# A change to a kernel

A Trainium2 kernel in raw Bass for eight cores. Each change is traced through the code before it is run; then its result is given, and at the end why.

## The inputs

The reference program's inputs, by name, type and shape, before any split over the cores:

~~~text
x: float32 [4, 512, 512]
ctx_2048: float32 [4, 512, 512]
L0_attn_Wq: float32 [512, 512]
L0_attn_bq: float32 [512]
L0_attn_Wk: float32 [512, 512]
L0_attn_bk: float32 [512]
L0_attn_Wv: float32 [512, 512]
L0_attn_bv: float32 [512]
L0_attn_Wo: float32 [512, 512]
L0_attn_bo: float32 [512]
L0_ffn_gate_w: float32 [2816, 512]
L0_ffn_down_w: float32 [512, 1408]
L0_ffn_gate_norm_w: float32 [512]
L0_ffn_down_norm_w: float32 [1408]
L1_attn_W_qkv: float32 [512, 6144]
L1_attn_conv_w: float32 [6144, 1, 4]
L1_attn_W_z: float32 [512, 2048]
L1_attn_W_b: float32 [512, 16]
L1_attn_W_a: float32 [512, 16]
L1_attn_dt_bias: float32 [16]
L1_attn_A_log: float32 [16]
L1_attn_norm_weight: float32 [128]
L1_attn_W_out: float32 [2048, 512]
L1_xattn_Wh: float32 [4, 128, 128]
L1_xattn_wg_w: float32 [512, 512]
L1_xattn_wo_w: float32 [512, 512]
L1_xattn_gn_gamma: float32 [512]
L1_xattn_gn_beta: float32 [512]
L1_ffn_Wc: float32 [1024, 512]
L1_ffn_temperature: float32 []
L1_ffn_genes: float32 [1024, 64]
L1_ffn_Wd: float32 [512, 64]
L1_ffn_Wu: float32 [512, 64]
L1_ffn_norm_w: float32 [512]
L1_ffn_scale: float32 []
~~~

## The kernel

This version passes the check below. Parts that the changes do not touch are left out, as marked.

~~~python
from contextlib import ExitStack
import numpy as np
import concourse.bass as bass
from concourse import mybir
F32 = mybir.dt.float32
BF16 = mybir.dt.bfloat16
ALU = mybir.AluOpType
ACT = mybir.ActivationFunctionType
AX = mybir.AxisListType
P = 128
CORES = 8
B, SEQ, D = 4, 512, 512
OWN = SEQ // CORES
OWN_TILES = B * OWN // P
KT = D // P
TPB = SEQ // P
TILES = B * TPB
# ... lines 18 to 29 left out
    def step(self, name):
        self.last = (self.last + 1) % len(self.names)
        assert self.names[self.last] == name, (self.names[self.last], name)
        return self.sem, 1
# ... lines 34 to 41 left out
def linear_attention(nc, A, x_tok, squares, columns, psum):
    FIRST_BANK = 6
    with ExitStack() as ctx:
        def sb(name, shape, dt=F32):
            return ctx.enter_context(nc.sbuf_tensor("la_" + name, shape, dt))
# ... lines 47 to 57 left out
        std, rstd = sb("std", [P, TPB]), sb("rstd", [P, TPB])
# ... lines 59 to 66 left out
        act_did = Steps(sem("act_did"), each("q_relu", KT)[1:] + each("k_relu", TPB) + each("z_eps", KT) + each("std", TPB))
# ... lines 68 to 156 left out
        def _(act):
# ... lines 158 to 172 left out
            for b in range(0, B):
# ... lines 174 to 189 left out
                for j in range(TPB):
                    act.wait_ge(*dve_did.now(b, f"moments{j}"))
                    act.activation(std[:, j:j + 1], moments[:, j, 1:2], ACT.Sqrt,
                                   bias=columns[:, V_LN_EPS:V_LN_EPS + 1]).then_inc(*act_did.step(f"std{j}"))
# ... lines 194 to 211 left out
        def _(dve):
            dve.sem_inc(*dve_did.start())
            dve.wait_ge(rows_in, 96)
            for b in range(0, B):
# ... lines 216 to 226 left out
                for n in range(KT // 2):
                    dve.wait_ge(*pe_did.now(b, f"kv{n}"))
                    both = psum[4 + n][:, 0:2 * (P + 1)].rearrange("p (j e) -> p j e", e=P + 1)
                    for name, dst, src in (("kv", kv, both[:, :, 0:P]), ("ksum", ksum, both[:, :, P:P + 1].to_broadcast([P, 2, P]))):
# ... lines 231 to 248 left out
                for j in range(TPB):
                    dve.wait_ge(*act_did.now(b, f"std{j}"))
                    dve.reciprocal(rstd[:, j:j + 1], std[:, j:j + 1]).then_inc(*dve_did.step(f"rstd{j}"))
# ... lines 252 to 259 left out
def cross_attention(nc, A, x_tok, squares, columns, psum, raw, raw_in, w_tern, w_mean, inv_rms):
    G = P // 64
    with ExitStack() as ctx:
        def sb(name, shape, dt=F32):
            return ctx.enter_context(nc.sbuf_tensor("xa_" + name, shape, dt))
# ... lines 265 to 269 left out
        all_moments, std, rstd = sb("all_moments", [P, TILES, 2]), sb("std", [P, TILES]), sb("rstd", [P, TILES])
# ... lines 271 to 285 left out
        act_norm = Steps(sem("act_norm"), ["std"] + each("square", LN_TILES) + ["rms"])
        dve_norm = Steps(sem("dve_norm"), ["rstd"] + each("norm", LN_TILES))
        _, N, WIDTH = w_tern.shape
        parts = ((0, KT), (KT, N))
# ... lines 290 to 298 left out
        def has(t):
            return 0 <= t < TILES
# ... lines 301 to 331 left out
        def _(pe):
# ... lines 333 to 370 left out
            def weight_totals(t):
                pe.wait_ge(*mixed_did.before(t, "did"))
                pe.wait_ge(*act_sum.now(0, f"sum{N - 1}"))
                for k, (a, b) in enumerate(parts):
# ... lines 375 to 403 left out
        def _(act):
# ... lines 405 to 426 left out
            def deviations(k):
                some = slice(k * LN_TILES, (k + 1) * LN_TILES)
                act.wait_ge(*stats_did.now((k + 1) * LN_TILES - 1, "kept"))
                act.activation(std[:, some].unsqueeze(2), all_moments[:, some, 1:2], ACT.Sqrt,
                               bias=columns[:, V_LN_EPS:V_LN_EPS + 1]).then_inc(*act_norm.step("std"))
            def square(k, j):
                n = k * LN_TILES + j
                act.wait_ge(*dve_norm.now(k, f"norm{j}"))
                act.wait_ge(*(act_norm.now(k, f"square{j - 1}") if j else act_norm.before(k, f"square{LN_TILES - 1}")))
                act.activation(squared[:, :], x_tok[:, n, :], ACT.Square, accum_out=square_sum[:, n:n + 1]) \
                    .then_inc(*act_norm.step(f"square{j}"))
            def root_mean_squares(k):
                some = slice(k * LN_TILES, (k + 1) * LN_TILES)
                act.wait_ge(*act_norm.now(k, f"square{LN_TILES - 1}"))
                act.activation(rms[:, some], square_sum[:, some], ACT.Sqrt, scale=1.0 / D,
                               bias=columns[:, V_RMS_EPS:V_RMS_EPS + 1]).then_inc(*act_norm.step("rms"))
            for t in range(-1, TILES):
# ... lines 444 to 459 left out
                if has(t) and k >= 0 and step == 0:
                    if k:
                        for j in range(2, LN_TILES):
                            square(k - 1, j)
                        root_mean_squares(k - 1)
                    deviations(k)
                elif has(t) and k >= 0 and step == 2:
                    for j in range(2):
                        square(k, j)
            last = TILES // LN_TILES - 1
            for j in range(2, LN_TILES):
                square(last - 1, j)
            root_mean_squares(last - 1)
            deviations(last)
            for j in range(LN_TILES):
                square(last, j)
            root_mean_squares(last)
        @block.vector
        def _(dve):
# ... lines 479 to 509 left out
            def weight_means():
                dve.wait_ge(*pe_tern.now(0, "total"))
                for k, (a, b) in enumerate(parts):
# ... lines 513 to 524 left out
                dve.tensor_scalar(raw[:, n, :], raw[:, n, :], 1.0, ROUND, ALU.min, ALU.add).then_inc(*dve_tern.step(f"high{n}"))
            def inverse_deviations(k):
                some = slice(k * LN_TILES, (k + 1) * LN_TILES)
                dve.wait_ge(*act_norm.now(k, "std"))
                dve.reciprocal(rstd[:, some], std[:, some]).then_inc(*dve_norm.step("rstd"))
            def normalise(k, j):
                n = k * LN_TILES + j
                dve.wait_ge(*dve_norm.now(k, "rstd"))
                dve.tensor_scalar(x_tok[:, n, :], x_tok[:, n, :], all_moments[:, n, 0:1], rstd[:, n:n + 1],
                                  ALU.subtract, ALU.mult).then_inc(*dve_norm.step(f"norm{j}"))
            for t in range(-1, TILES):
                if has(t + 1):
                    maxima(t + 1, 0)
                if has(t):
                    inverses(t)
                if has(t - 1):
                    normalised_mix(t - 1)
                if has(t):
                    copy(t, 0)
                if has(t + 1):
                    maxima(t + 1, 1)
                if has(t):
                    copy(t, 1)
                if has(t + 1):
                    maxima(t + 1, 2)
                if has(t):
                    copy(t, 2)
                if has(t + 1):
                    maxima(t + 1, 3)
                if has(t):
                    if t == MEANS:
                        weight_means()
                    copy(t, 3)
                if has(t - 1):
                    statistics(t - 1)
                if FIRST_LOW <= t < FIRST_LOW + N:
                    clip_weights(t - FIRST_LOW)
                k, step = divmod(t - LN_TILES - 2, LN_TILES)
                if has(t) and k >= 0 and step == 0:
                    inverse_deviations(k)
                    for j in range(2):
                        normalise(k, j)
                elif has(t) and k >= 0 and step == 1:
                    for j in range(2, LN_TILES):
                        normalise(k, j)
            normalised_mix(TILES - 1)
            statistics(TILES - 1)
            last = TILES // LN_TILES - 1
            inverse_deviations(last)
            for j in range(LN_TILES):
                normalise(last, j)
            dve.wait_ge(*act_norm.now(last, "rms"))
            dve.reciprocal(inv_rms[:, :], rms[:, :])
def ternary_ffn(nc, A, x_tok, squares, columns, psum, w_tern, w_mean, inv_rms):
    INTER = A["down_t"].shape[0]
    IT = INTER // P
    CHUNK = INTER // 4
    S = 2
    with ExitStack() as ctx:
        def sb(name, shape, dt=F32):
            return ctx.enter_context(nc.sbuf_tensor("tf_" + name, shape, dt))
        gate_norm, down_norm = sb("gate_norm", [P, D]), sb("down_norm", [P, INTER])
        ident, live = sb("ident", [P, P], BF16), sb("live", [P, TILES])
        xn, xq = [sb(f"xn{s}", [P, D]) for s in range(S)], [sb(f"xq{s}", [P, D], BF16) for s in range(S)]
        xq_t = [sb(f"xq_t{s}", [P, KT, P], BF16) for s in range(S)]
        tanh = [sb(f"tanh{k}", [P, CHUNK]) for k in range(2)]
        h, square = [[sb(f"h{s}{d}", [P, INTER]) for s in range(S)] for d in range(2)], sb("square", [P, INTER])
        hq = [sb(f"hq{s}", [P, INTER], BF16) for s in range(S)]
        hq_t = [sb(f"hq_t{s}", [P, IT, P], BF16) for s in range(S)]
        all_moments, std, rstd = sb("all_moments", [P, TILES, 2]), sb("std", [P, TILES]), sb("rstd", [P, TILES])
        DVE_TILES, shift = 10, sb("shift", [P, TILES])
        small = [sb(f"small{s}", [P, 20]) for s in range(S)]
        (AM1, Q1, F1, SS2, SD2, R2, AM2, Q2, F2) = range(9)
        HALVES = ((9, 10), (11, 12))
        stats, moments = sb("stats", [P, S, 6]), sb("moments", [P, S, 2])
        def col(s, k):
            return small[s][:, k:k + 1]
        def gate_w(c, up, k):
            return w_tern[:, c, up * INTER + k * CHUNK:up * INTER + (k + 1) * CHUNK]
        down_w = w_tern[:, KT:, :].rearrange("p a b -> p (a b)")
        def sem(name):
            return ctx.enter_context(nc.semaphore("tf_" + name))
        norms_in, ident_ready, std_did, rstd_did, shift_did = (sem(n) for n in ("norms_in", "ident_ready", "std_did", "rstd_did", "shift_did"))
        PAIRS = TILES // S
        def both(*names):
            return [f"{n}{s}" for n in names for s in range(S)]
        def parts(*names):
            return [f"{n}{s}{k}" for s in range(S) for k in range(4) for n in names]
# ... lines 613 to 619 stand in the diff
            ("dve_gate", parts("gated", "h")),
            ("dve_output", [f"{n}{s}" for s in range(S) for n in ("max", "rms", "scale", "back")] + both("hq_t")
             + [f"{n}{s}" for s in range(S) for n in ("res", "stats", "moments", "kept")])))
        pool_gate = Steps(sem("pool_gate"), both("hn"))
        block = ctx.enter_context(nc.Block())
        def has(i):
            return 0 <= i < PAIRS
        @block.sync
        def _(sp):
            sp.dma_start(gate_norm[:, :], A["gate_norm"].partition_broadcast(P)).then_inc(norms_in, 16)
            sp.dma_start(down_norm[:, :], A["down_norm"].partition_broadcast(P)).then_inc(norms_in, 16)
            sp.dma_start(live[:, :], A["live"]).then_inc(norms_in, 16)
        @block.gpsimd
        def _(pool):
            pool.sem_inc(*pool_gate.start())
            pool.wait_ge(norms_in, 48)
            def weighted_product(i, s):
                pool.wait_ge(*act_gate.now(i, f"square{s}"))
                pool.tensor_tensor(h[i % 2][s][:, :], h[i % 2][s][:, :], down_norm[:, :], ALU.mult).then_inc(*pool_gate.step(f"hn{s}"))
            for i in range(PAIRS):
                for s in range(S):
                    weighted_product(i, s)
        @block.tensor
        def _(pe):
            for e in (pe_input, pe_gate, pe_output):
                pe.sem_inc(*e.start())
            pe.wait_ge(ident_ready, 1)
            def turn_input(i, s):
                pe.wait_ge(*act_input.now(i, f"xq{s}"))
                pe.wait_ge(*(act_input.now(i, "xq_t0") if s else dve_output.now(i - 2, f"hq_t{S - 1}")))
                for c in range(KT):
                    mm = pe.transpose(psum[4][:, 0:KT * P // 2].bitcast(BF16)[:, c * P:(c + 1) * P],
                                      xq[s][:, c * P:(c + 1) * P], ident[:, :])
                mm.then_inc(*pe_input.step(f"turn{s}"))
            def gate_and_up(i, s, k):
                pe.wait_ge(*act_input.now(i, f"xq_t{s}"))
                pe.wait_ge(*(dve_gate.now(i, f"h{s if k > 1 else 0}{(k + 2) % 4}") if s or k > 1
                             else dve_gate.now(i - 1, f"h{S - 1}{k + 2}")))
                for up in range(2):
                    for c in range(KT):
                        mm = pe.matmul(psum[k % 2 * 2 + up][:, 0:CHUNK], xq_t[s][:, c, :],
                                       gate_w(c, up, k), start=c == 0, stop=c == KT - 1)
                mm.then_inc(*pe_gate.step(f"up{s}{k}"))
            def turn_product(i, s):
                pe.wait_ge(*act_output.now(i, f"hq{s}"))
                pe.wait_ge(*(dve_output.now(i, "hq_t0") if s else act_input.now(min(i + 1, PAIRS - 1), f"xq_t{S - 1}")))
                for c in range(8):
                    mm = pe.transpose(psum[4][:, :].bitcast(BF16)[:, c * P:(c + 1) * P],
                                      hq[s][:, c * P:(c + 1) * P], ident[:, :])
                mm.then_inc(*pe_output.step(f"turn{s}a"))
                pe.wait_ge(*(act_output.now(i, "hq_t0") if s else act_output.now(i - 1, f"hq_t{S - 1}")))
                for c in range(8, IT):
                    mm = pe.transpose(psum[5][:, 0:(IT - 8) * P // 2].bitcast(BF16)[:, (c - 8) * P:(c - 7) * P],
                                      hq[s][:, c * P:(c + 1) * P], ident[:, :])
                mm.then_inc(*pe_output.step(f"turn{s}b"))
            def down(i, s):
                pe.wait_ge(*dve_output.now(i, f"hq_t{s}"))
                pe.wait_ge(*act_output.now(i, f"hq_t{s}"))
                pe.wait_ge(*dve_output.now(i - 1, f"res{s}"))
                for c in range(IT):
                    mm = pe.matmul(psum[6 + s][:, :], hq_t[s][:, c, :], down_w[:, c * D:(c + 1) * D],
                                   start=c == 0, stop=c == IT - 1)
                mm.then_inc(*pe_output.step(f"down{s}"))
            for s in range(S):
                turn_input(0, s)
            for i in range(-1, PAIRS):
                def gate(s, *which):
                    if has(i + 1):
                        for k in which:
                            gate_and_up(i + 1, s, k)
                gate(0, 0, 1, 2)
                if has(i):
                    turn_product(i, 0)
                gate(0, 3)
                gate(1, 0)
                if has(i):
# ... lines 696 to 707 stand in the diff
                act.sem_inc(*e.start())
            act.activation(ident[:, :], squares[:, C_IDENT, :], ACT.Copy).then_inc(ident_ready, 1)
            def round_input(i, s):
                act.wait_ge(*dve_input.now(i, f"scale{s}"))
                act.activation(xn[s][:, :], xn[s][:, :], ACT.Identity, scale=col(s, Q1),
                               bias=columns[:, V_ROUND:V_ROUND + 1]).then_inc(*act_input.step(f"round{s}"))
            def quantised_input(i, s):
                act.wait_ge(*pe_input.now(i - 1, f"turn{s}"))
                act.wait_ge(*act_input.now(i, f"round{s}"))
                act.activation(xq[s][:, :], xn[s][:, :], ACT.Identity,
                               bias=columns[:, V_MROUND:V_MROUND + 1]).then_inc(*act_input.step(f"xq{s}"))
            def turned_input(i, s):
                act.wait_ge(*pe_input.now(i, f"turn{s}"))
                act.activation(xq_t[s][:, :, :], psum[4][:, 0:KT * P // 2].bitcast(BF16).rearrange("p (c n) -> p c n", n=P),
                               ACT.Copy).then_inc(*act_input.step(f"xq_t{s}"))
            def tanh_gate(i, s, k):
                act.wait_ge(*(dve_gate.now(i, f"h{s if k > 1 else 0}{(k + 2) % 4}") if s or k > 1
                              else dve_gate.now(i - 1, f"h{S - 1}{k + 2}")))
                act.wait_ge(*pe_gate.now(i, f"up{s}{k}"))
                act.activation(tanh[k % 2][:, :], psum[k % 2 * 2][:, 0:CHUNK], ACT.Tanh,
                               scale=col(s, HALVES[i % 2][0])).then_inc(*act_gate.step(f"tanh{s}{k}"))
            def square_sum(i, s):
                act.wait_ge(*dve_gate.now(i, f"h{s}3"))
                act.wait_ge(*dve_output.now(i - 1, f"rms{s}"))
                act.activation(square[:, :], h[i % 2][s][:, :], ACT.Square, accum_out=col(s, SS2)) \
                    .then_inc(*act_gate.step(f"square{s}"))
            def std_product(i, s):
                act.wait_ge(*act_gate.now(i, f"square{s}"))
                act.activation(col(s, SD2), col(s, SS2), ACT.Sqrt, scale=1.0 / INTER,
                               bias=columns[:, V_RMS_EPS:V_RMS_EPS + 1]).then_inc(*act_gate.step(f"std{s}"))
            def round_product(i, s):
                act.wait_ge(*dve_output.now(i, f"scale{s}"))
                act.activation(h[i % 2][s][:, :], h[i % 2][s][:, :], ACT.Identity, scale=col(s, Q2),
                               bias=columns[:, V_ROUND:V_ROUND + 1]).then_inc(*act_output.step(f"round{s}"))
            def quantised_product(i, s):
                act.wait_ge(*pe_output.now(i - 1, f"turn{s}b"))
                act.wait_ge(*act_output.now(i, f"round{s}"))
                act.activation(hq[s][:, :], h[i % 2][s][:, :], ACT.Identity,
                               bias=columns[:, V_MROUND:V_MROUND + 1]).then_inc(*act_output.step(f"hq{s}"))
            def turned_product(i, s):
                act.wait_ge(*pe_output.now(i - 1, f"down{s}"))
# ... lines 749 to 757 stand in the diff
                        step(i + 1, *args)
# ... lines 759 to 789 stand in the diff
            act.wait_ge(shift_did, 1)
            for t in range(DVE_TILES, TILES):
                act.activation(x_tok[:, t, :], x_tok[:, t, :], ACT.Identity, scale=rstd[:, t:t + 1], bias=shift[:, t:t + 1])
        @block.vector
        def _(dve):
            for e in (dve_input, dve_gate, dve_output):
                dve.sem_inc(*e.start())
            dve.wait_ge(norms_in, 48)
            def scaled_input(i, s):
                t = i * S + s
                dve.wait_ge(*act_input.now(i - 1, f"xq{s}"))
                dve.scalar_tensor_tensor(xn[s][:, :], x_tok[:, t, :], inv_rms[:, t:t + 1], gate_norm[:, :], ALU.mult, ALU.mult) \
                    .then_inc(*dve_input.step(f"xn{s}"))
                dve.wait_ge(*dve_input.now(i, f"xn{s}"))
                dve.tensor_reduce(col(s, AM1), xn[s][:, :], AX.X, ALU.max, apply_absolute_value=True) \
                    .then_inc(*dve_input.step(f"max{s}"))
                dve.drain()
                dve.tensor_scalar(col(s, F1), col(s, AM1), 1e-5, 1.0 / 127.0, ALU.max, ALU.mult)
                dve.drain()
                dve.reciprocal(col(s, Q1), col(s, F1)).then_inc(*dve_input.step(f"scale{s}"))
                half, half2 = HALVES[i % 2]
                dve.tensor_scalar(col(s, half), col(s, F1), w_mean[:, 0:1], 0.5, ALU.mult, ALU.mult)
                dve.drain()
                dve.tensor_scalar(col(s, half2), col(s, half), col(s, half), 2.0, ALU.mult, ALU.mult) \
                    .then_inc(*dve_input.step(f"half{s}"))
            def gated_product(i, s, k):
                gate, up = psum[k % 2 * 2][:, 0:CHUNK], psum[k % 2 * 2 + 1][:, 0:CHUNK]
                dve.wait_ge(*act_gate.now(i, f"tanh{s}{k}"))
                dve.scalar_tensor_tensor(tanh[k % 2][:, :], tanh[k % 2][:, :], 1.0, gate, ALU.add, ALU.mult) \
                    .then_inc(*dve_gate.step(f"gated{s}{k}"))
                dve.wait_ge(*act_output.now(i - 2, f"hq{s}"))
                dve.wait_ge(*dve_gate.now(i, f"gated{s}{k}"))
                dve.scalar_tensor_tensor(h[i % 2][s][:, k * CHUNK:(k + 1) * CHUNK], tanh[k % 2][:, :],
                                         col(s, HALVES[i % 2][1]), up, ALU.mult, ALU.mult).then_inc(*dve_gate.step(f"h{s}{k}"))
            def product_scales(i, s):
                dve.wait_ge(*pool_gate.now(i, f"hn{s}"))
                dve.tensor_reduce(col(s, AM2), h[i % 2][s][:, :], AX.X, ALU.max, apply_absolute_value=True) \
                    .then_inc(*dve_output.step(f"max{s}"))
                dve.wait_ge(*act_gate.now(i, f"std{s}"))
                dve.reciprocal(col(s, R2), col(s, SD2)).then_inc(*dve_output.step(f"rms{s}"))
                dve.wait_ge(*dve_output.now(i, f"rms{s}"))
                dve.tensor_scalar(col(s, AM2), col(s, AM2), col(s, R2), 1e-5, ALU.mult, ALU.max)
                dve.drain()
                dve.tensor_scalar(col(s, AM2), col(s, AM2), 1.0 / 127.0, None, ALU.mult)
                dve.drain()
                dve.reciprocal(col(s, Q2), col(s, AM2))
                dve.drain()
                dve.tensor_scalar(col(s, Q2), col(s, Q2), col(s, R2), None, ALU.mult).then_inc(*dve_output.step(f"scale{s}"))
                dve.tensor_scalar(col(s, F2), col(s, AM2), w_mean[:, 1:2], None, ALU.mult) \
                    .then_inc(*dve_output.step(f"back{s}"))
            def turned_product(i, s):
                dve.wait_ge(*pe_output.now(i - 1, f"down{s}"))
                dve.wait_ge(*pe_output.now(i, f"turn{s}a"))
                dve.tensor_copy(hq_t[s][:, 0:8, :], psum[4][:, :].bitcast(BF16)
                                .rearrange("p (c n) -> p c n", n=P)).then_inc(*dve_output.step(f"hq_t{s}"))
            def sums(i, s):
                t = i * S + s
                dve.wait_ge(*dve_output.now(i, f"back{s}"))
                dve.wait_ge(*pe_output.now(i, f"down{s}"))
                dve.scalar_tensor_tensor(x_tok[:, t, :], psum[6 + s][:, :], col(s, F2), x_tok[:, t, :], ALU.mult, ALU.add) \
                    .then_inc(*dve_output.step(f"res{s}"))
                dve.wait_ge(*dve_output.now(i, f"res{s}"))
                dve.bn_stats(stats[:, s, :], x_tok[:, t, :]).then_inc(*dve_output.step(f"stats{s}"))
                dve.wait_ge(*dve_output.now(i, f"stats{s}"))
                dve.bn_aggr(moments[:, s, :], stats[:, s, :]).then_inc(*dve_output.step(f"moments{s}"))
                dve.wait_ge(*dve_output.now(i, f"moments{s}"))
                dve.tensor_copy(all_moments[:, t:t + 1, :], moments[:, s:s + 1, :]).then_inc(*dve_output.step(f"kept{s}"))
            for s in range(S):
                scaled_input(0, s)
            for i in range(-1, PAIRS):
                def gate(s, *which):
                    if has(i + 1):
                        for k in which:
                            gated_product(i + 1, s, k)
                def output(step, s):
                    if has(i):
                        step(i, s)
# ... lines 867 to 887 stand in the diff
            dve.wait_ge(norms_in, 48)
            dve.tensor_tensor(rstd[:, :], rstd[:, :], live[:, :], ALU.mult).then_inc(rstd_did, 1)
            dve.wait_ge(rstd_did, 2)
            dve.scalar_tensor_tensor(shift[:, :].unsqueeze(2), all_moments[:, :, 0:1], -1.0, rstd[:, :].unsqueeze(2),
                                     ALU.mult, ALU.mult).then_inc(shift_did, 1)
            for t in range(DVE_TILES):
                dve.tensor_scalar(x_tok[:, t, :], x_tok[:, t, :], all_moments[:, t, 0:1], rstd[:, t:t + 1],
                                  ALU.subtract, ALU.mult)
def delta_attention(nc, A, x_tok, x_own, squares, columns, psum, later):
    H, C, S, TAPS, HP = 16, TPB, 2, 4, P // 2
    PAIRS = H * B // S
    Q, K, V, Z = range(4)
    HALO = OWN + TAPS - 1
    Z0 = 2 ** FIRST_LEVEL
    NB = P // Z0
    BLOCKS = S * NB * S * C
    grams = nc.dram_tensor("da_grams", (S, NB, S * C, Z0, Z0), F32, kind="Internal").ap()
    inverses = nc.dram_tensor("da_inverses", (S, NB, S * C, Z0, Z0), F32, kind="Internal").ap()
    sums_dram = nc.dram_tensor("da_decay_sums", (H, TILES, P), F32, kind="Internal").ap()
    KEYS, TOKENS, VALUES, GRAMS, SCALES, HEADS = 5, 5, 4, 4, 8, 3
    SOLVED = 3
    with ExitStack() as outer:
        x_t = outer.enter_context(nc.sbuf_tensor("da_x_t", [P, KT, B, SEQ], F32))
        sum_q = outer.enter_context(nc.sbuf_tensor("da_sum_q", [P, OWN_TILES, H], F32))
        sum_o = outer.enter_context(nc.sbuf_tensor("da_sum_o", [P, OWN_TILES, H], F32))
        norm_col = outer.enter_context(nc.sbuf_tensor("da_norm_col", [P, 1], F32))
        w_out_in = outer.enter_context(nc.semaphore("da_w_out_in"))
        o_own = x_tok[:, 0:TILES // 2, :].rearrange("p t d -> p (t d)").rearrange("p (a h n) -> p a h n", a=OWN_TILES, h=H)
        n_both = [x_tok[:, TILES // 2 + d * S:TILES // 2 + (d + 1) * S, :].rearrange("p s (c n) -> p s c n", c=C) for d in range(GRAMS)]
        w_out = x_t[:, :, :, :].rearrange("p c b n -> p (c b) n")
        with ExitStack() as ctx:
            def sb(name, shape, dt=F32):
                return ctx.enter_context(nc.sbuf_tensor("da_" + name, shape, dt))
            def sem(name):
                return ctx.enter_context(nc.semaphore("da_" + name))
            def two(name, shape, dt=F32):
                return [sb(f"{name}{s}", shape, dt) for s in range(S)]
            ident = squares[:, C_IDENT, :]
            dt_bias, neg_a = sb("dt_bias", [P, H]), sb("neg_a", [P, H])
            taps = sb("taps", [P, H, 3 * TAPS])
            gains = sb("gains", [P, 2, TILES, H])
            g_log, neg_decay, decay_end = (sb(n, [P, TILES, H]) for n in ("g_log", "neg_decay", "decay_end"))
            own_decay = sb("own_decay", [P, OWN_TILES, H])
            cum = sb("cum", [P, H, TILES])
            weights = two("weights", [P, KT, 4, P])
            k_feat = [sb(f"k_feat{d}", [P, S, SEQ]) for d in range(KEYS)]
            k_tok, v_tok = ([sb(f"{n}{d}", [P, S, C, P]) for d in range(deep)] for n, deep in (("k_tok", TOKENS), ("v_tok", VALUES)))
            v_feat, half_tanh = two("v_feat", [P, SEQ]), two("half_tanh", [P, SEQ])
            sums, eps_sums, inv_sums = (sb(n, [P, S, C]) for n in ("sums", "eps_sums", "inv_sums"))
            root = [sb(f"root{d}", [P, S, C]) for d in range(2)]
            scales = sb("scales", [P, SCALES, S, 2, C])
            squared, squared_o = sb("squared", [P, C, P]), sb("squared_o", [P, P])
            diff = [sb(f"diff{d}", [P, S, C, P]) for d in range(2)]
            t_, y32, y64 = sb("t", [P, S, C, HP]), two("y32", [P, C, Z0]), two("y64", [P, C, HP])
            u_both = [sb(f"u{d}", [P, S, C, P]) for d in range(2)]
            g_in, g_abs, g_exp, decay = (k_tok[3][:, n // 2, n % 2 * 2:n % 2 * 2 + 2, :].rearrange("p c n -> p (c n)")
                                         .rearrange("p (c h) -> p c h", h=H) for n in range(4))
            cum_rows = k_tok[4][:, 0, 0:2, :]
            w_ba = v_tok[3][:, 0, 0, :].rearrange("p (c n) -> p c n", c=KT)
            ba_rows = v_tok[3][:, 1, :, :].rearrange("p c n -> p (c n)")
# ... lines 948 to 965 left out
            act_pre = Steps(sem("act_pre"), each("x_t", TILES)[0::2] + ["neg_a", "ba_rows", "tanh", "abs", "exp", "log", "decay", "cum", "to_end", "end", "cum_rows"])
# ... lines 967 to 983 left out
            act_query = Steps(sem("act_query"), ["tap", "tanh", "square", "tanh_z"])
            act_output = Steps(sem("act_output"), ["o_state"])
            act_squared = Steps(sem("act_squared"), ["square"])
# ... lines 987 to 1005 left out
            def has(i):
                return 0 <= i < PAIRS
# ... lines 1008 to 1110 left out
            def _(pe):
# ... lines 1112 to 1175 left out
                def norms(h):
                    pe.wait_ge(*act_query.now(h, "square"))
# ... lines 1178 to 1317 left out
            def _(act):
# ... lines 1319 to 1323 left out
                def gates_and_decays():
# ... lines 1325 to 1329 left out
                    act.activation(gains[:, 0, :, :].rearrange("p (b c) h -> p b c h", b=B),
                                   psum[7][:, :].rearrange("p (c b n) -> p b c n", c=C, b=B)[:, :, :, 0:H],
                                   ACT.Tanh, scale=0.5).then_inc(*act_pre.step("tanh"))
# ... lines 1333 to 1357 left out
                def tanh(i, s, n, name):
# ... lines 1359 to 1418 left out
                def query_ends(h):
                    act.wait_ge(*dve_query.now(h, "tap3"))
                    act.wait_ge(*pe_out.now(2 * (h - HEADS) + 1, "out"))
                    act.activation(q_own[h % HEADS][:, :, :], conv_q[:, :, :], ACT.Tanh, scale=0.5).then_inc(*act_query.step("tanh"))
                def query_squares(h):
                    act.wait_ge(*dve_query.now(h, "silu"))
                    act.wait_ge(*pe_query.now(h - 1, "norms"))
                    act.activation(square_q[:, :, :], q_own[h % HEADS][:, :, :], ACT.Square).then_inc(*act_query.step("square"))
# ... lines 1427 to 1438 left out
                def squared_output(i):
                    act.wait_ge(*pool_output.now(i, "gated"))
                    act.wait_ge(*act_squared.now(i - 1, "square"))
                    act.activation(squared_o[:, :], o_own[:, i % 2, i // 2, :], ACT.Square,
                                   accum_out=sum_o[:, i % 2, i // 2:i // 2 + 1]).then_inc(*act_squared.step("square"))
# ... lines 1444 to 1446 left out
                for it in range(PAIRS + SOLVED + 1):
# ... lines 1448 to 1456 left out
                    if has(a - 1):
                        tanh(a - 1, 1, 1, "v")
# ... lines 1459 to 1463 left out
                    if has(a):
                        tanh(a, 0, 0, "k")
                        tap(a, 1, 0, "k")
                    scan(r, weighted, 1)
                    if has(a):
# ... lines 1469 to 1473 left out
                        tanh(a, 1, 0, "k")
# ... lines 1475 to 1490 left out
                    if has(a):
                        tanh(a, 0, 1, "v")
# ... lines 1493 to 1545 left out
            def _(dve):
# ... lines 1547 to 1551 left out
                def gates_and_decays():
                    dve.wait_ge(*act_pre.now(0, "neg_a"))
                    dve.tensor_scalar(neg_a[:, :], neg_a[:, :], -1.0, None, ALU.mult).then_inc(*dve_pre.step("neg_a"))
                    dve.wait_ge(*act_pre.now(0, "tanh"))
# ... lines 1556 to 1662 left out
                def silu_q(h):
                    dve.wait_ge(*act_query.now(h, "tanh"))
# ... lines 1665 to 1683 left out
                def output(i):
                    dve.wait_ge(*act_output.now(i, "o_state"))
                    dve.tensor_tensor(o_own[:, i % 2, i // 2, :], within, o_state[:, :], ALU.add).then_inc(*dve_output.step("o"))
                gates_and_decays()
                decay_sums()
                for it in range(PAIRS + SOLVED + 1):
# ... lines 1690 to 1728 left out
                    if has(r):
                        output(r)
# ... lines 1731 to 1737 left out
def delta_outputs(nc, A, x_own, gated, sum_o, sum_q, norm_col, w_out, w_out_in, squares, columns, psum, held):
    H, T = gated.shape[2], OWN_TILES
    with ExitStack() as ctx:
        def sb(name, shape, dt=F32):
            return ctx.enter_context(nc.sbuf_tensor("do_" + name, shape, dt))
# ... lines 1743 to 1747 left out
        std = sb("std", [P, T])
        groups = [(t, g) for t in range(T) for g in range(H // 4)]
        pe_did = Steps(sem("pe_did"), [f"turn{t}{g}" for t, g in groups] + each("y", T))
        act_did = Steps(sem("act_did"), ["norm_q"] + each("std", T) + [f"turn{t}{g}" for t, g in groups] + each("ln_std", T))
# ... lines 1752 to 1774 left out
        def _(act):
# ... lines 1776 to 1778 left out
            for t in range(T):
                act.wait_ge(*dve_did.now(0, f"q2{t}"))
                act.activation(o_std[:, t, :], sum_o[:, t, :], ACT.Sqrt, scale=1.0 / P,
                               bias=columns[:, V_DELTA_EPS:V_DELTA_EPS + 1]).then_inc(*act_did.step(f"std{t}"))
# ... lines 1783 to 1786 left out
            for t in range(T):
                act.wait_ge(*dve_did.now(0, f"moments{t}"))
                act.activation(std[:, t:t + 1], moments[:, t, 1:2], ACT.Sqrt, bias=columns[:, V_LN_EPS:V_LN_EPS + 1]) \
                    .then_inc(*act_did.step(f"ln_std{t}"))
        @block.vector
        def _(dve):
# ... lines 1793 to 1797 left out
            for t in range(T):
# ... lines 1799 to 1801 left out
                dve.wait_ge(*act_did.now(0, f"std{t}"))
# ... lines 1803 to 1810 left out
            for t in range(T):
# ... lines 1812 to 1818 left out
                dve.reciprocal(rstd[:, t:t + 1], std[:, t:t + 1]).then_inc(*dve_did.step(f"rstd{t}"))
# ... lines 1820 to 1824 left out
        def sb(name, shape):
            return ctx.enter_context(nc.sbuf_tensor("rt_" + name, shape, F32, side="right"))
# ... lines 1827 to 1850 left out
def retention(nc, A, x_own, squares, columns, psum, held, tables, inv_rms):
    H, T, S = D // P, OWN_TILES, B // OWN_TILES
    w_h, w_h_t, mask, ctx_t, ctx_tok = held.w_h, held.w_h_t, held.mask, held.ctx_t, held.ctx_tok
    w_gate, w_o, gamma, beta = held.w_gate, held.w_o, held.gamma, held.beta
    with ExitStack() as ctx:
        def sb(name, shape, dt=F32):
            return ctx.enter_context(nc.sbuf_tensor("rt_" + name, shape, dt))
# ... lines 1858 to 1861 left out
        gate, mixed, mixed_t, y, square = (sb(n, [P, T, D]) for n in ("gate", "mixed", "mixed_t", "y", "square"))
        stats, moments, rstd = sb("stats", [P, 2 * T, 6]), sb("moments", [P, 2 * T, 2]), sb("rstd", [P, 2 * T])
        square_sum, rms, std = sb("square_sum", [P, T]), sb("rms", [P, T]), sb("std", [P, 2 * T])
# ... lines 1865 to 1869 left out
        pe_did = Steps(sem("pe_did"), each("gate", T) + [f"{n}{t}" for t in range(T) for n in ("turn", "y")])
        act_did = Steps(sem("act_did"), each("gate", T) + each("turn", T) + each("square", T) + ["rms"])
        act_std = Steps(sem("act_std"), each("std", 2 * T))
# ... lines 1873 to 1880 left out
        def _(pe):
# ... lines 1882 to 1925 left out
            def gates():
                pe.wait_ge(held.rest_in, 64)
                for t in range(T):
                    for c in range(KT):
                        mm = pe.matmul(turn_bank[t][:, :], x_t[:, c, t * P:(t + 1) * P], w_gate[:, c, :], start=c == 0, stop=c == KT - 1)
                    mm.then_inc(*pe_did.step(f"gate{t}"))
# ... lines 1932 to 1956 left out
        def _(act):
# ... lines 1958 to 1970 left out
            def deviation(k, moments_did, eps):
                act.wait_ge(*dve_did.now(0, moments_did))
                act.activation(std[:, k:k + 1], moments[:, k, 1:2], ACT.Sqrt, bias=columns[:, eps:eps + 1]) \
                    .then_inc(*act_std.step(f"std{k}"))
            for t in range(T):
                act.wait_ge(*pe_did.now(0, f"gate{t}"))
                act.activation(gate[:, t, :], turn_bank[t][:, :], ACT.Relu).then_inc(*act_did.step(f"gate{t}"))
# ... lines 1978 to 1984 left out
            for t in range(T):
                act.wait_ge(*dve_did.now(0, f"ln{t}"))
                act.activation(square[:, t, :], x_own[:, t, :], ACT.Square, accum_out=square_sum[:, t:t + 1]) \
                    .then_inc(*act_did.step(f"square{t}"))
            act.wait_ge(*act_did.now(0, f"square{T - 1}"))
# ... lines 1990 to 1992 left out
        def _(dve):
# ... lines 1994 to 2015 left out
            def norm_of(k, src, names):
# ... lines 2017 to 2019 left out
                dve.wait_ge(*act_std.now(0, f"std{k}"))
                dve.reciprocal(rstd[:, k:k + 1], std[:, k:k + 1]).then_inc(*dve_did.step(names[2]))
                dve.wait_ge(*dve_did.now(0, names[2]))
            for t in range(T):
# ... lines 2024 to 2026 left out
                for name, row, op, before in (("gamma", gamma[:, :], ALU.mult, "gn"), ("beta", beta[:, :], ALU.add, "gamma"),
                                              ("mixed", gate[:, t, :], ALU.mult, "beta")):
                    dve.wait_ge(*dve_did.now(0, f"{before}{t}"))
                    if name == "mixed":
                        dve.wait_ge(*act_did.now(0, f"gate{t}"))
# ... lines 2032 to 2043 left out
        def sb(name, shape):
            return ctx.enter_context(nc.sbuf_tensor("gt_" + name, shape, F32))
# ... lines 2046 to 2059 left out
def gene_ffn(nc, A, x_own, squares, columns, psum, tables, inv_rms):
    GENES, GD = A["genes"].shape
    ROUNDS, S = 4, OWN_TILES
    MARK = -3.0e38
    with ExitStack() as ctx:
        def sb(name, shape, dt=F32):
            return ctx.enter_context(nc.sbuf_tensor("gf_" + name, shape, dt))
# ... lines 2067 to 2078 left out
        std = two("std", [P, 1])
        ident = squares[:, C_IDENT, :]
        stored, t_ready = sem("stored"), sem("t_ready")
        both = lambda names: [f"{n}{s}" for n in names for s in range(S)]
        per = lambda names: [f"{n}{s}" for s in range(S) for n in names]
        pe_did = Steps(sem("pe_did"), both(["turn_x"]) + per(["logit_a", "logit_b"]) + per(["turn_a", "turn_b"])
                       + both(["mix"]) + per(["down", "up"]))
        act_did = Steps(sem("act_did"), both(["x_t"]) + both(["logit_a"]) + both(["exp"])
                        + both(["turned_b"]) + both(["mix"]) + both(["tanh"]) + both(["std"]))
        dve_did = Steps(sem("dve_did"), per(["xn"]) + per(["logit_b", "negmax", "marked"])
                        + per(["kept"]) + per(["inv"]) + both(["turned_a"]) + per(["up", "gated"])
# ... lines 2090 to 2103 left out
        def _(pe):
            pe.sem_inc(*pe_did.start())
            pe.wait_ge(w_c_in, 16)
            for i in range(0, OWN_TILES // S):
                for s in range(S):
                    pe.wait_ge(*dve_did.now(i, f"xn{s}"))
                    pe.wait_ge(*act_did.before(i, f"tanh{s}"))
# ... lines 2111 to 2113 left out
                for s in range(S):
                    pe.wait_ge(*act_did.now(i, f"x_t{s}"))
                    for n, name in enumerate("ab"):
                        if n:
                            pe.wait_ge(*dve_did.before(i, f"up{s}"))
# ... lines 2119 to 2137 left out
                for s in range(S):
# ... lines 2139 to 2141 left out
                    pe.matmul(bank(s, 1)[:, :], mix_t[s][:, :], w_up[:, :], start=True, stop=True) \
                        .then_inc(*pe_did.step(f"up{s}"))
        @block.scalar
        def _(act):
            act.sem_inc(*act_did.start())
            act.wait_ge(t_ready, 2)
            for i in range(0, OWN_TILES // S):
# ... lines 2149 to 2168 left out
                for s in range(S):
                    act.wait_ge(*dve_did.now(i, f"inv{s}"))
                    act.wait_ge(*pe_did.now(i, f"down{s}"))
                    act.activation(down[s][:, :], bank(s, 0)[:, :], ACT.Tanh, scale=col(s, INV)) \
                        .then_inc(*act_did.step(f"tanh{s}"))
                for s in range(S):
                    act.wait_ge(*dve_did.now(i, f"moments{s}"))
                    act.activation(std[s][:, :], moments[s][:, 1:2], ACT.Sqrt,
                                   bias=columns[:, V_LN_EPS:V_LN_EPS + 1]).then_inc(*act_did.step(f"std{s}"))
        @block.vector
        def _(dve):
# ... lines 2180 to 2185 left out
            for i in range(0, OWN_TILES // S):
# ... lines 2187 to 2224 left out
                for s in range(S):
                    dve.wait_ge(*pe_did.now(i, f"up{s}"))
                    dve.scalar_tensor_tensor(y[s][:, :], bank(s, 1)[:, :], col(s, INV_SCALE), xn[s][:, :],
                                             ALU.mult, ALU.mult).then_inc(*dve_did.step(f"up{s}"))
                    dve.wait_ge(*act_did.now(i, f"tanh{s}"))
                    dve.wait_ge(*dve_did.now(i, f"up{s}"))
# ... lines 2231 to 2240 left out
                for s in range(S):
                    dve.wait_ge(*act_did.now(i, f"std{s}"))
                    dve.reciprocal(col(s, RSTD), std[s][:, :]).then_inc(*dve_did.step(f"rstd{s}"))
# ... lines 2244 to 2249 left out
        def sb(name, shape, scope=ctx):
            return scope.enter_context(nc.sbuf_tensor(name, shape, F32))
        squares, columns = sb("squares", [P, N_SQUARES, P]), sb("columns", [P, N_COLUMNS])
        x_own = sb("x_own", [P, OWN_TILES, D])
        psum = [ctx.enter_context(nc.psum_tensor(f"bank{i}", [P, 512], F32)) for i in range(8)]
# ... lines 2255 to 2313 left out
    for core in range(CORES):
# ... lines 2315 to 2351 left out
~~~

## The check

Each version is built for the chip and then run in the instruction-level simulator with its race detector on. The run must end, and the outputs must be finite and agree with the reference within bounds. A version can fail by a data race, a semaphore race, a deadlock, NaN or inf, wrong values, a read of memory that it has not written, or a refusal by the build. The simulator fills memory that was never written with NaN and refuses most reads of bytes that still belong to an earlier tile.

## Change 1, to the kernel above

~~~diff
--- before.py
+++ after.py
@@ -613,7 +613,7 @@
         pe_input, pe_gate, pe_output = (Steps(sem(n), names) for n, names in (
             ("pe_input", both("turn")), ("pe_gate", parts("up")), ("pe_output", ["turn0a", "turn0b", "turn1a", "turn1b", "down0", "down1"])))
         act_input, act_gate, act_output = (Steps(sem(n), names) for n, names in (
-            ("act_input", both("round", "xq", "xq_t")), ("act_gate", parts("tanh")[0:5] + ["square0"] + parts("tanh")[5:] + both("square")[1:] + both("std")),
+            ("act_input", ["round0", "xq0", "round1", "xq1", "xq_t0", "xq_t1"]), ("act_gate", parts("tanh")[0:6] + ["square0"] + parts("tanh")[6:] + both("square")[1:] + both("std")),
             ("act_output", ["round0", "hq0", "round1", "hq1", "hq_t0", "hq_t1"])))
         dve_input, dve_gate, dve_output = (Steps(sem(n), names) for n, names in (
             ("dve_input", [f"{n}{s}" for s in range(S) for n in ("xn", "max", "scale", "half")]),
@@ -696,12 +696,14 @@
                     turn_product(i, 1)
                     down(i, 0)
                 gate(1, 1)
+                if has(i + 2):
+                    turn_input(i + 2, 0)
+                gate(1, 2)
+                if has(i + 2):
+                    turn_input(i + 2, 1)
                 if has(i):
                     down(i, 1)
-                gate(1, 2, 3)
-                if has(i + 2):
-                    for s in range(S):
-                        turn_input(i + 2, s)
+                gate(1, 3)
         @block.scalar
         def _(act):
             for e in (act_input, act_gate, act_output):
@@ -749,9 +751,11 @@
                 act.wait_ge(*pe_output.now(i, f"turn{s}b"))
                 act.activation(hq_t[s][:, 8:IT, :], psum[5][:, 0:(IT - 8) * P // 2].bitcast(BF16)
                                .rearrange("p (c n) -> p c n", n=P), ACT.Copy).then_inc(*act_output.step(f"hq_t{s}"))
-            for step in (round_input, quantised_input, turned_input):
-                for s in range(S):
-                    step(0, s)
+            for s in range(S):
+                round_input(0, s)
+                quantised_input(0, s)
+            for s in range(S):
+                turned_input(0, s)
             for i in range(-1, PAIRS):
                 def gate(step, *args):
                     if has(i + 1):
@@ -759,31 +763,33 @@
                 def output(step, s):
                     if has(i):
                         step(i, s)
-                def quantise(step):
+                def quantise(step, s):
                     if has(i + 2):
-                        for s in range(S):
-                            step(i + 2, s)
+                        step(i + 2, s)
                 gate(tanh_gate, 0, 0)
+                gate(tanh_gate, 0, 1)
                 output(round_product, 0)
-                gate(tanh_gate, 0, 1)
                 output(quantised_product, 0)
+                gate(tanh_gate, 0, 2)
                 output(round_product, 1)
-                gate(tanh_gate, 0, 2)
+                gate(tanh_gate, 0, 3)
                 output(quantised_product, 1)
-                gate(tanh_gate, 0, 3)
+                quantise(round_input, 0)
+                quantise(quantised_input, 0)
+                gate(tanh_gate, 1, 0)
                 output(turned_product, 0)
-                gate(tanh_gate, 1, 0)
+                quantise(round_input, 1)
+                quantise(quantised_input, 1)
+                gate(tanh_gate, 1, 1)
+                output(turned_product, 1)
                 gate(square_sum, 0)
-                output(turned_product, 1)
-                gate(tanh_gate, 1, 1)
-                quantise(round_input)
                 gate(tanh_gate, 1, 2)
-                quantise(quantised_input)
+                quantise(turned_input, 0)
+                quantise(turned_input, 1)
                 gate(tanh_gate, 1, 3)
                 gate(square_sum, 1)
                 for s in range(S):
                     gate(std_product, s)
-                quantise(turned_input)
             act.wait_ge(*dve_output.now(PAIRS - 1, f"kept{S - 1}"))
             act.activation(std[:, :].unsqueeze(2), all_moments[:, :, 1:2], ACT.Sqrt,
                            bias=columns[:, V_LN_EPS:V_LN_EPS + 1]).then_inc(std_did, 1)
@@ -867,21 +873,22 @@
                 def quantise(step, s):
                     if has(i + 2):
                         step(i + 2, s)
+                gate(0, 0)
                 output(product_scales, 0)
-                gate(0, 0)
+                gate(0, 1)
                 output(product_scales, 1)
-                gate(0, 1, 2)
+                gate(0, 2)
+                quantise(scaled_input, 0)
+                gate(0, 3)
                 output(turned_product, 0)
-                gate(0, 3)
-                quantise(scaled_input, 0)
-                output(turned_product, 1)
                 gate(1, 0)
                 quantise(scaled_input, 1)
                 gate(1, 1)
+                output(turned_product, 1)
+                gate(1, 2)
                 output(sums, 0)
-                gate(1, 2)
+                gate(1, 3)
                 output(sums, 1)
-                gate(1, 3)
             dve.wait_ge(std_did, 1)
             dve.reciprocal(rstd[:, :], std[:, :]).then_inc(rstd_did, 1)
             dve.wait_ge(rstd_did, 1)
~~~

### Trace

1. The hunks in the diff's order.
 - `act_input` names become round0, xq0, round1, xq1, xq_t0, xq_t1. In `act_gate`, square0 moves from after five tanh steps to after six.
 - PE: `turn_input(i + 2, 0)` (xq[0], psum[4]) moves between gate(1,1) and gate(1,2). `turn_input(i + 2, 1)` moves between gate(1,2) and `down(i, 1)`. gate(1,3) becomes last.
 - ACT prologue: round and quantise are paired per s, then the two `turned_input` calls.
 - ACT loop: `quantise` takes s. The product and input steps and square_sum 0 are reordered. `turned_input` 0 and 1 (xq_t[0], xq_t[1], psum[4]) move before `tanh_gate(1, 3)`.
 - DVE loop: gates, product_scales, scaled_input, turned_product and sums are reordered.

2. Do the names match the issue order that `step` asserts? ACT gate steps run tanh00 to tanh03, tanh10, tanh11, square0, tanh12, tanh13, square1, std0, std1. `parts("tanh")[0:6]` is tanh00 to tanh03, tanh10, tanh11, so it agrees. act_input runs round0, xq0, round1, xq1, xq_t0, xq_t1 in the prologue and again in the loop. act_output runs round0, hq0, round1, hq1, hq_t0, hq_t1. dve_output runs scales 0 and 1, hq_t0, hq_t1, sums 0 and 1, as named. dve_input keeps s order, and the gate order 00..13 is kept on PE and DVE. pe_output keeps turn0, turn1, down0, down1. No assertion fires.

3. Can the first trip, i = -1, move? The products are absent. PE issues up00, up01, up02, up03, up10 and up11 of pair 0. It then reaches `turn_input(1, 0)`, waiting for xq0 of pair 1 and `dve_output.now(-1, "hq_t1")`, a value before the first pair. ACT makes xq0 of pair 1 after tanh03, once DVE has run scaled_input(1,0), which sits before DVE's gate(0,3). DVE's scaled_input(1,0) needs xq0 of pair 0, from the prologue. No cycle appears. scaled_input(1,1) follows DVE gate(1,0), which needs tanh10, and ACT issues tanh10 before `round_input(1, 1)`. This closes as well.

4. Middle trip, i = 3, for a cycle. hq0(3) needs scale0(3), which DVE issues after h00(4); tanh00(4) comes first on ACT. PE's turn_product(3,0) needs hq0(3) and then lets up03(4) go. ACT has only round1 before tanh03, and round1 needs scale1(3), after h01(4), already possible. turn_product(3,1) needs hq1(3), DVE's hq_t0(3) and ACT's hq_t0(3). ACT's hq_t0 follows tanh10(4), whose up10(4) PE issued earlier. `turn_input(5, 0)` needs DVE's hq_t1(3), which follows h11(4), from up11(4), issued before it. ACT's square0(4) needs h03(4). tanh12(4) needs up12(4), after turn_input(5,0). ACT's xq_t0(5) then frees `turn_input(5, 1)`. No cycle is found.

5. Is psum[4] shared safely? Before `turn_input(5, 0)` writes it, its last reader is DVE's turned_product(3,1), and `dve_output.now(i - 2, f"hq_t{S - 1}")` names exactly pair 3. `turn_input(5, 1)` waits on `act_input.now(i, "xq_t0")`. The next `turn_product(4, 0)` waits on xq_t1 of pair 5. Ordered in all three places.

6. Are the halves columns ready when read? tanh00 of pair j waits for h12 of pair j-1, which DVE issues after both scaled_inputs of pair j. VectorE is strict FIFO in the Trainium skill's account of the queues, and those inputs also carry increments earlier than h12. For pair 0, ACT's prologue waits for scale1, which follows half0, and tanh10 waits for h02, which follows half1. The slots alternate through `HALVES[i % 2]`, and pair j-2's tanh reads were waited for by DVE. Closed.

7. xn and xq: `scaled_input` waits for xq of the previous pair, and `quantised_input` waits for the previous pair's `turn{s}` on PE. Pairing rounds with quantises changes neither wait. xq is closed by `pe_input.now(i - 1, f"turn{s}")`, xn by `scaled_input`'s wait for xq.

8. xq_t has one buffer per s: `xq_t = [sb(f"xq_t{s}", ...) for s in range(S)]`, with S = 2. Its readers are the matmuls of `gate_and_up(i, s, k)`, with `xq_t[s][:, c, :]` as stationary operand for all k from 0 to 3. Its writer is `turned_input`, whose only wait is `pe_input.now(i, f"turn{s}")`. What therefore holds pair i+2's write behind pair i+1's reads? PE's issue order does, where the turn follows the last gate matmul of the same s, with matmuls completing in program order, as "TensorE: Matmul & The Clock Gate" states.
 - s = 0: turn0(i+2) follows up03(i+1) on PE. Ordered.
 - s = 1: turn1(i+2) follows up12(i+1), but up13(i+1) is issued afterwards, as `gate(1, 3)` after `down(i, 1)`. Its increment says nothing about up13.

9. The s = 1 case at i = -1. PE issues up12(0), then turn1(1) with its increment. `down(-1, 1)` is skipped. PE then waits for `act_input.now(0, "xq_t1")`, long satisfied, and h11(0), and reads xq_t[1] in eight matmuls with `gate_w(c, up, 3)`. ACT, after tanh12(0) and xq_t0(1), waits only for turn1(1) and writes xq_t[1] with pair 1's values. Could another wait order them? h11(0) precedes that ACT write and does not depend on it. The ACT write does not wait for up13(0); that wait is in `tanh_gate(0, 1, 3)`, issued after the write. So neither side is ordered against the other. If ACT writes first, the third chunk of pair 0's odd tile mixes in the next pair's tokens. The same holds at every i up to PAIRS-3 (TILES is 16, so PAIRS is 8): i = 3 has turn1(5) ahead of up13(4), with down(3,1)'s matmuls lying between and widening the window. At i = 6 and 7, has(i + 2) is false and nothing overwrites.

10. Remaining places. `square_sum(i+1, 0)` waits for h03 and rms0(i); the Pool product waits for square0. `sums` waits for back and down of its own pair. `down(i, 1)` waits for res1(i-1), already issued by DVE in the previous trip. Psum banks 0 to 3 keep their h waits. No second fault appears.

11. The operands and sizes are unchanged, the assertions hold, and no cycle shows. The one fault is ACT's write of xq_t[1] for pair i+2 against PE's read in `gate_and_up(i + 1, 1, 3)`, unordered on every schedule from the first trip. Wrong values could follow from it, but the race detector should meet the unordered pair first. Forecast: a data race in SBUF on `xq_t1`.

Verdict before the run: it fails with a data race (chance of passing: 3 in 100).

### Result

The version failed with a data race.

~~~text
RaceCondition: Single-core race (core 0)
WRITE(tf_xq_t1) without proper synchronization with prior op READ(tf_xq_t1) which is PE instruction #1331, but this WRITE is only synchronized with PE instructions through #1326.
Prior Instruction I-4126 :  PE Matmult out=[dt.float32@bank3_set:[[512, 128], [1, 352]]] in=[dt.bfloat16@w_tern_set+2464:[[16896, 128], [1, 352]], dt.bfloat16@tf_xq_t1_set:[[512, 128], [1, 128]]] start_tensor_calc=True stop_tensor_calc=False tile_size=(128, 128) tile_position=(0, 0) 
Current Instruction I-5267 : ACT Activation out=[dt.bfloat16@tf_xq_t1_set:[[512, 128], [1, 512]]] in=[dt.bfloat16@bank4_set:[[1024, 128], [1, 512]], 0, 1, 0] func=ActivationFunctionType.Copy  update:S[tf_act_input]++1
~~~

## Trying a fix

Steps 8 and 9 found it. PE #1326 ends `turn_input(1, 1)`; #1327 to #1330 fill bank2, and #1331 starts bank3 in `gate_and_up(0, 1, 3)`. ACT I-5267, writing tf_xq_t1, needs a wait on the previous pair's `up13`.

~~~diff
--- before.py
+++ after.py
@@ -720,4 +720,5 @@
                                bias=columns[:, V_MROUND:V_MROUND + 1]).then_inc(*act_input.step(f"xq{s}"))
             def turned_input(i, s):
+                act.wait_ge(*pe_gate.now(i - 1, f"up{s}3"))
                 act.wait_ge(*pe_input.now(i, f"turn{s}"))
                 act.activation(xq_t[s][:, :, :], psum[4][:, 0:KT * P // 2].bitcast(BF16).rearrange("p (c n) -> p c n", n=P),
~~~

The count of `up{s}3` comes after all reads of `xq_t[s]` by the previous pair, so both slots are closed. The new risk is a cycle: ACT now waits for up13(i+1), which needs h11(i+1) and `down(i, 1)`. Both rest on ACT work issued earlier, including `hq_t1`, so none appears. The prologue's value for pair -1 lies before the first step, as in other waits. A hidden second fault remains possible. Chance of passing: 92 in 100.

The patched version passed the check.

The pass confirms that the wait on `up{s}3` orders the write without blocking, a run in the simulator and not on a chip. It is a cure. At s = 0 it adds no order, since turn0 already follows up03 on PE. At s = 1 ACT's write can no longer overlap up13, nor `down(i, 1)`, which PE issues between turn1 and up13 where pair i exists. That pair -1's value is met rests on the left-out `Steps`; the pass bears it out.

## Why change 1 failed

With one buffer per slot, a writer on another engine than the reader must wait for a count that follows the last read. In the passing kernel `gate(1, 2, 3)` stood before both turns, so turn1's count covered up13. The rule comes from the code's waits and the message. The engines run independently by the Trainium skill's architecture page, so a chip could mix in the next pair's tokens (not run).

The trace in hindsight. Step 8 decided it by asking what holds ACT's write behind PE's reads, and step 9 followed it at i = -1, which the instruction numbers fit: #1331 is the fifth after #1326, while in a later trip the matmuls of `down(i, 1)` would lie between.

- Step 4 is false in "ACT has only round1 before tanh03". After hq0, ACT issues tanh02, then round1, then tanh03. PE issued up02 before `turn_product(i, 0)`, so the no-cycle finding stands.
- Step 9 is false in "the third chunk": k = 3 is the fourth of k = 0 to 3. Its "h11(0) precedes that ACT write" does not hold either. At i = -1 neither ACT nor PE waits for h11(0) before the write: `tanh_gate(0, 1, 2)` and up12 wait for h10, and the turns need no later gate product. The finding that the write and the read are unordered stands.

The patched version keeps the whole new issue order and adds one wait, which settles the doubts on deadlock, step names and psum[4] as far as the check goes.

To carry over. When a producer step is moved ahead of part of its consumer's loop on the same engine, recheck every single-buffered operand whose overwrite is guarded only by that producer's semaphore: the last reads may now be issued after the increment.
